# A change to a kernel

A Trainium2 kernel in raw Bass. Each change is traced through the code before it is run; then its result is given, and at the end why.

## The inputs

From the reference program:

~~~python
kernel_name = 'mk_decoder_preln_d1_seqx_r8_9d40ed'
~~~

The reference program's inputs, by name, type and shape:

~~~text
x: float32 [4, 512, 128]
ctx_1024: float32 [4, 77, 128]
L0_attn_w_norm_in: float32 [128]
L0_attn_conv_w: float32 [128, 4]
L0_attn_conv_b: float32 [128]
L0_attn_wq: float32 [128, 512]
L0_attn_wk: float32 [128, 512]
L0_attn_wv: float32 [128, 1024]
L0_attn_w_out: float32 [1024, 128]
L0_attn_w_spike: float32 [128, 512]
L0_attn_w_au: float32 [128, 64]
L0_attn_b_au: float32 [64]
L0_attn_w_ad: float32 [64, 512]
L0_attn_b_ad: float32 [512]
L0_attn_alpha_spike: float32 [1, 8, 64]
L0_attn_w_beta: float32 [128, 8]
L0_attn_b_beta: float32 [8]
L0_attn_beta_spike: float32 [1, 8, 64]
L0_attn_w_hn: float32 [8, 128]
L0_attn_w_u1: float32 [128, 64]
L0_attn_b_u1: float32 [64]
L0_attn_w_u2: float32 [64, 128]
L0_attn_b_u2: float32 [128]
L0_attn_w_ffn: float32 [128]
L0_attn_w_ff1: float32 [128, 512]
L0_attn_w_ff3: float32 [128, 512]
L0_attn_w_ff2: float32 [512, 128]
L0_xattn_Wq: float32 [128, 1024]
L0_xattn_bq: float32 [1024]
L0_xattn_Wk: float32 [128, 1024]
L0_xattn_bk: float32 [1024]
L0_xattn_Wv: float32 [128, 1024]
L0_xattn_bv: float32 [1024]
L0_xattn_Wo: float32 [1024, 128]
L0_xattn_bo: float32 [128]
L0_xattn_ln_gamma: float32 [128]
L0_xattn_ln_beta: float32 [128]
L0_ffn_k0: bool [256, 512]
L0_ffn_k1: bool [512, 512]
L0_ffn_k2: bool [512, 128]
L0_ffn_s0: float32 []
L0_ffn_s1: float32 []
L0_ffn_s2: float32 []
~~~

## The kernel

This version passes the check below. Parts that the changes do not touch are left out, as marked.

~~~python
from contextlib import ExitStack
import concourse.bass as bass
from concourse import mybir
P = 128
F32 = mybir.dt.float32
U32 = mybir.dt.uint32
U8 = mybir.dt.uint8
ACT = mybir.ActivationFunctionType
ALU = mybir.AluOpType
AX = mybir.AxisListType
VEC = {}
_at = 0
# ... lines 13 to 19 left out
def decoder_kernel(nc, x, ctx_in, vec_in, wq, wk, w_spike, wv, w_out, w_au, w_ad, w_beta, w_u1, w_u2,
                   w_ff1, w_ff3, w_ff2, Wq, Wk, Wv, Wo, k0, k1, k2, out):
    B, T, D = x.shape
# ... lines 23 to 25 left out
    HP = wq.shape[1] // P
    C = 64
    NC = T // C
    LEVELS = 6
# ... lines 30 to 33 left out
    S = ctx_in.shape[1]
# ... lines 35 to 37 left out
    with ctx:
# ... lines 39 to 42 left out
        banks = ctx.enter_context(nc.psum_tensor("banks", [P, 8 * 512], F32))
        bank = [banks[:, 512 * i:512 * i + 512] for i in range(8)]
# ... lines 45 to 236 left out
        xt_mm, xt_ok = sem("xt_mm"), sem("xt_ok")
# ... lines 238 to 242 left out
        ab_mm, zal_ok, al0_ok, alpha_ok = sem("ab_mm"), sem("zal_ok"), sem("al0_ok"), sem("alpha_ok")
# ... lines 244 to 253 left out
        NINV = LEVELS - 1
        NX = NINV - 1
# ... lines 256 to 325 left out
        with nc.Block() as block:
# ... lines 327 to 345 left out
            def _(gp):
# ... lines 347 to 425 left out
                def products(n):
# ... lines 427 to 430 left out
                    gp.wait_ge(alpha_ok, (n.c + 1) * HP)
# ... lines 432 to 448 left out
                def body(prev, cur, nxt, aft, aft2, gate, gate_old, scan, ramp):
# ... lines 450 to 456 left out
            def _(ve):
# ... lines 458 to 490 left out
                def scale_key(n):
                    ve.wait_ge(alpha_ok, (n.c + 1) * HP)
# ... lines 493 to 518 left out
                        by = tot_two[n.two][l].rearrange("p a (j s) -> p a j s", s=2)[:, :, :, 1:2]\
                            .broadcast_to([P, HP, W >> l, 1 << l])
                        ve.wait_ge(ks_ok, n.it * NKS + l)
                    ve.tensor_tensor(first, first, by, ALU.mult).then_inc(ks_ok, 1)
                def diagonal(n):
                    if n.it == 0:
                        ve.wait_ge(zeroed, NZERO)
                        ve.wait_ge(cleared, 2)
                    ve.tensor_tensor(EA[:, n.three, LEVELS], diag_out, eye.unsqueeze(1).broadcast_to([P, HP, C]), ALU.mult)\
                        .then_inc(aq_ok, 1)
                    ve.wait_ge(aq_ok, n.it + 1)
                def keep(n, l):
                    late = late_mask[:, l].rearrange("p (j t) -> p j t", t=1 << l).bitcast(U32).unsqueeze(1).unsqueeze(1)\
                        .broadcast_to([P, 2, HP, W >> l, 1 << l])
                    pair = EA[:, n.three].rearrange("p e a t -> p e (a t)")[:, l:LEVELS + 1:LEVELS - l]
                    kept = pair.rearrange("p x (a j s t) -> p x a j s t", a=HP, s=2, t=1 << l)[:, :, :, :, 1]
                    if l:
                        ve.wait_ge(e_ok, n.it * LEVELS + l)
                    ve.copy_predicated(kept, late, level_out(l).rearrange("p a x j t -> p x a j t")).then_inc(e_ok, 1)
                def add_x(n, l):
                    ve.wait_ge(x_mm, n.it * NX + l)
                    at_ = first_half(X, l)
                    ve.tensor_tensor(at_, at_, packed(psZX_half, l), ALU.add).then_inc(x_ok, 1)
                def add_xt(n, l):
                    ve.wait_ge(xt_mm, n.it * NINV + l)
                    at_ = second_half(XT[:, n.two], l)
                    ve.tensor_tensor(at_, at_, packed(psXT, l), ALU.add).then_inc(xt_ok, 1)
                def update(n, half):
                    ve.wait_ge(s_dec, n.it + 1)
                    ve.wait_ge(s_mm, n.it + 1)
                    heads = slice(2 * half, 2 * half + 2)
                    ve.tensor_tensor(state[:, n.b, heads, :], state[:, n.b, heads, :], value_out[:, heads], ALU.add)\
                        .then_inc(s_ok, 1)
                def spikes(g):
                    ve.wait_ge(fired, (g.c + 1) * C + 1)
                    if g.n >= 2:
                        ve.wait_ge(beta_mm, g.n - 1)
                    ve.tensor_scalar(by_chunk(spk[:, g.two]), g.tokens(aT[:, g.hp]), 1.0, None, ALU.is_gt)\
                        .then_inc(spk_ok, 1)
                def drive(g):
                    ve.wait_ge(ab_mm, g.n + 1)
                    ve.wait_ge(spk_ok, g.n + 1)
                    if g.n:
                        ve.wait_ge(al0_ok, g.n)
                    ve.scalar_tensor_tensor(zal, spk[:, g.two], v("alpha_spike", g.hp), psG[:, 0:B * C],
                                            ALU.mult, ALU.add).then_inc(zal_ok, 1)
                def alpha(g):
                    ve.wait_ge(al0_ok, g.n + 1)
                    ve.wait_ge(count_mm, g.n + 1)
                    ve.scalar_tensor_tensor(by_chunk_as(g, g.tokens(aT[:, g.hp])), counts_by_chunk(g), 0.0,
                                            by_chunk_as(g, by_chunk(al0)), ALU.is_equal, ALU.max).then_inc(alpha_ok, 1)
                def beta(g):
                    ve.wait_ge(be0_ok, g.n + 1)
                    if g.c >= 2:
                        ve.wait_ge(keys_ok, (g.c - 1) * B)
                    ve.scalar_tensor_tensor(counts_as(g, beta_ring[:, g.c % 2, g.hp]), counts(g), 0.0,
                                            counts_as(g, be0), ALU.is_gt, ALU.mult).then_inc(beta_ok, 1)
                def scale_out():
                    ve.wait_ge(wout_ld, 16)
                    for h in range(2 * HP):
                        ve.tensor_scalar(wout_sb[:, h, :], wout_sb[:, h, :], v("w_hn", h), None, ALU.mult)\
                            .then_inc(wout_ok, 1)
                def spike(t, h):
                    if t is not None and h % 2 == 0:
                        charge(ve, t + h // 2)
                    if t is not None and h % 2 == 1:
                        fire(ve, t + h // 2)
                def body(prev, cur, nxt, aft, aft2, gate, gate_old, scan, ramp):
                    for l in range(1, NINV + 1):
                        h = 6 * (l - 1)
                        if ramp == 0 and l != 3:
                            four_scales(1 + l // 4, (l % 4) // 2 if l < 4 else l - 4)
                        if ramp == 1 and l < 3:
                            four_scales(3, l - 1)
# ... lines 593 to 603 stand in the diff
                        spike(scan, h + 3)
                        if aft:
                            suffix(aft, l)
# ... lines 607 to 612 stand in the diff
                        if l == 2 and gate_old:
                            beta(gate_old)
                        if l == 3 and aft2:
                            scale_key(aft2)
                        if l == 4 and aft2:
                            scale_query(aft2)
                    spike(scan, 6 * NINV)
                    if cur:
                        update(cur, 0)
                        update(cur, 1)
                    if aft2:
                        prefix(aft2, 0)
                        suffix(aft2, 0)
                    spike(scan, 6 * NINV + 1)
# ... lines 627 to 634 stand in the diff
                    row_sums(k)
                ve.memset(neg_mem, 0.0).then_inc(fired, 1)
                ve.wait_ge(vec_in_ok, 16)
                ve.wait_ge(w_loaded, 16 * 9)
                ve.tensor_copy(wbeta_rep, wbeta_sb.rearrange("p (a b) -> p a b", b=2).unsqueeze(3)
                               .broadcast_to([P, HP, 2, DK])).then_inc(gate_w, 1)
                ve.wait_ge(masks, 2)
                for hp in range(HP):
                    ve.tensor_scalar(bspike_bd[:, hp, :], bdones[:, :], v("beta_spike", hp), None, ALU.mult)\
                        .then_inc(gate_w, 1)
                ve.wait_ge(masks, 2 + 3 * LEVELS)
                for l in range(LEVELS):
                    halves = mask[:, l, :].rearrange("p (x j s t) -> p x j s t", x=2, s=2, t=1 << l)[:, :, :, 1, :]
                    ve.tensor_tensor(late_mask[:, l].rearrange("p (j t) -> p j t", t=1 << l), halves[:, 0], halves[:, 1],
                                     ALU.add).then_inc(folded, 1)
                ve.wait_ge(eye_ok, 1)
                ve.tensor_tensor(eye, ident[:, 0:C], ident[:, C:2 * C], ALU.add).then_inc(folded, 1)
                ve.wait_ge(folded, NFOLD)
                first = [Gate(g) for g in range(HP)]
                keep_h(0)
                done = scan_to(10, 0)
                keep_au(0)
                done = scan_to(14, done)
                keep_h(1)
                done = scan_to(8, done)
                keep_au(1)
                done = scan_to(8, done)
                keep_h(2)
                done = scan_to(8, done)
                keep_au(2)
                done = scan_to(4, done)
                keep_h(3)
                done = scan_to(8, done)
                keep_au(3)
                done = scan_to(C - done, done)
                spikes(first[0])
                invert(0)
                drive(first[0])
                spikes(first[1])
                done = scan_to(2, done)
                alpha(first[0])
                for j in range(3):
                    scale(0, j)
                done = scan_to(1, done)
                beta(first[0])
                scale(0, 3)
                done = scan_to(2, done)
                drive(first[1])
                spikes(first[2])
                done = scan_to(2, done)
                alpha(first[1])
                for j in range(4, 7):
                    scale(0, j)
                done = scan_to(1, done)
                beta(first[1])
                scale(0, 7)
                done = scan_to(2, done)
                drive(first[2])
                spikes(first[3])
                done = scan_to(2, done)
                alpha(first[2])
                done = scan_to(5, done)
                beta(first[2])
                done = scan_to(4, done)
                drive(first[3])
                done = scan_to(2, done)
                alpha(first[3])
                done = scan_to(2 * C - done, done)
                invert(1)
                rounds(body)
            @block.tensor
            def _(pe):
                def turn_in(k):
                    pe.wait_ge(hn_ok, k + 1)
                    if k >= 2:
                        pe.wait_ge(h0_ok, k - 1)
                    for b in range(B):
                        last = pe.transpose(bank[6 + k % 2][:, b * PAIR:(b + 1) * PAIR], hn(k)[:, b], ident[:, :])
                    last.then_inc(hn_mm, 1)
                def turn_z(k):
                    pe.wait_ge(zn_ok, k + 1)
                    pe.wait_ge(qk_ok, NQK)
                    if k >= 2:
                        pe.wait_ge(zT_ok, k - 1)
                    for b in range(B):
                        last = pe.transpose(bank[6 + k % 2][:, b * PAIR:(b + 1) * PAIR], zn(k)[:, b], ident[:, :])
                    last.then_inc(zn_mm, 1)
                def convolve(k):
                    pe.wait_ge(h0_ok, k + 1)
                    if k == 0:
                        pe.wait_ge(consts, 6)
                        pe.wait_ge(cw_ok, PAD + 1)
                    if k >= 2:
                        pe.wait_ge(h_ok, k - 1)
                    for j in range(PAD + 1):
                        last = pe.matmul(bank[k % 2][:, :], conv_diag[:, j, :], h0T[:, :, k * PAIR + j:k * PAIR + j + PAIR],
                                         start=j == 0, stop=j == PAD)
                    last.then_inc(conv_mm, 1)
                def drive_in(n):
                    pe.wait_ge(h_ok, n // HP + 1)
                    if n >= HP:
                        pe.wait_ge(qk_ok, NQK)
                        pe.wait_ge(zT_ok, NPAIR)
                        if n >= HP + 2:
                            pe.wait_ge(sd_ok, n - 1)
                    pe.matmul(bank[drive_bank(n)][:, :], wsp_sb[:, n % HP, :], in_pair(hT[:, :], n // HP), start=True, stop=True)\
                        .then_inc(sd_mm, 1)
                def gate_in(k):
                    pe.wait_ge(h_ok, k + 1)
                    pe.wait_ge(sd_ok, HP)
                    if k:
                        pe.wait_ge(au_ok, k)
                    pe.matmul(bank[AU_BANK][0:R, :], wau_sb[:, :], in_pair(hT[:, :], k), start=True, stop=True).then_inc(au_mm, 1)
                def project(n, count=1):
                    for m in range(n, n + count):
                        k, j = m // NQK, m % NQK
                        if m < 2:
                            pe.wait_ge(sd_ok, m + 1)
                        else:
                            pe.wait_ge(sq_ok, m - 1)
                        pe.wait_ge(h_ok, k + 1)
                        pe.matmul(bank[project_bank(m)][:, :], (wq_sb if j < HP else wk_sb)[:, j % HP, :], in_pair(hT[:, :], k),
                                  start=True, stop=True).then_inc(qk_mm, 1)
                def sum_squares(k, h):
                    pe.wait_ge(sq_ok, k * NQK + GROUPS * h + GROUPS)
                    if k == 0 and h == 0:
                        pe.wait_ge(sd_ok, HP)
                        pe.wait_ge(pick_ok, 3)
                    if k == 1 and h == 0:
                        pe.wait_ge(nrm_ok, 1)
                    at = ROWS - norm_row(k, h)
                    for g, rows in enumerate(group_rows):
                        last = pe.matmul(bank[SS_BANK][rows, :], pick[:, at:at + ROWS], sq_buf[:, GROUPS * h + g, :],
                                         start=k <= 1 and h == 0, stop=k in (0, NPAIR - 1) and h == 1, skip_group_check=True)
                    last.then_inc(ss_mm, 1)
                def spread_norm(k, h):
                    pe.wait_ge(nrm_inv, 1 + (k > 0))
                    if k == 0:
                        pe.wait_ge(spread_ok, 1)
                        pe.wait_ge(h0_ok, NPAIR)
                        pe.wait_ge(h_ok, NPAIR)
                    else:
                        pe.wait_ge(zT_ok, NPAIR)
                    pe.wait_ge(nrm_ok, 1 + (k > 0))
                    pe.wait_ge(sq_ok, NQ_ALL if k else NQK)
                    if k or h:
                        pe.wait_ge(qk_ok, k * NQK + GROUPS * h)
                    at = DK * norm_row(k, h)
                    for g, rows in enumerate(group_rows):
                        last = pe.matmul(bank[spread_bank(k, g)][:, :], spread[rows, at:at + 2 * DK],
# ... lines 785 to 792 stand in the diff
                        pe.wait_ge(zeroed, NZERO)
                        pe.wait_ge(cleared, 2)
                        pe.wait_ge(folded, NFOLD)
                        pe.wait_ge(sd_ok, NSD)
                        pe.wait_ge(qk_ok, NQK)
                    pe.wait_ge(kq_ok, n.it * NKQ + l + 1)
                    if l == 0:
                        pe.wait_ge(keys_ok, n.it + 1)
                    else:
                        pe.wait_ge(ks_ok, n.it * NKS + l)
                    if n.it or l:
                        pe.wait_ge(e_ok, n.it * LEVELS + l)
                    if l == 0:
                        for head in crossed:
                            (rows, hp), (to, a) = from_head(*head), at_level(*head)
                            pe.matmul(diag_out[to, a], KS[rows, n.two, hp], qT[rows, hp, n.tok],
                                      start=True, stop=True)
                    late = KQ[:, n.four].rearrange("p x a (j s t) -> p a x j s t", s=2, t=1 << l)[:, :, :, :, 1, :]
                    for head in crossed:
                        (rows, hp), (to, a) = from_head(*head), at_level(*head)
                        last = pe.matmul(level_out(l)[to, a], KS[rows, n.two, hp], late[rows, hp],
                                         start=True, stop=True)
                    last.then_inc(lvl_mm, 1)
                def turn_start(n):
                    if n.it == 0:
                        pe.wait_ge(sd_ok, NSD)
                        pe.wait_ge(qk_ok, NQ_ALL)
                    pe.wait_ge(x_init, n.it + 1)
                    pe.wait_ge(x_ok, n.it * NX)
                    for head in by_time:
                        (rows, a), (to, q) = at_xt(*head), at_x(*head)
                        last = pe.matmul(x0_out[to, q], XT[rows, n.two, a], eye[rows], start=True, stop=True)
                    last.then_inc(x0_mm, 1)
                def turn_ks(n):
                    pe.wait_ge(ks_ok, (n.it + 1) * NKS)
                    if n.it >= 2:
                        pe.wait_ge(s_ok, (n.it - 1) * 2)
                        pe.wait_ge(s_mm, n.it - 1)
                    for head in crossed:
                        (rows, hp), (to, a) = from_head(*head), to_time(*head)
                        last = pe.matmul(ksn_out[to, a], KS[rows, n.two, hp], eye[rows], start=True, stop=True)
                    last.then_inc(ksn_mm, 1)
                def make_z(n, l):
                    pe.wait_ge(e_ok, n.it * LEVELS + l + 1)
                    if n.it == 0 and l == 1:
                        pe.wait_ge(qk_ok, NQ_ALL)
                    if l == 1:
                        pe.wait_ge(x0_ok, n.it + 1)
                    else:
                        pe.wait_ge(x_ok, n.it * NX + l - 1)
                    for head in by_time:
                        (rows, a), (_, q), (to, z) = at_level(*head), at_x(*head), at_z(*head)
                        last = pe.matmul(packed(psZX_half, l)[to, z], EA[rows, n.three, l, a], first_half(X, l)[rows, q],
                                         start=True, stop=True)
                    last.then_inc(z_mm, 1)
                def make_x(n, l):
                    pe.wait_ge(z_ok, n.it * NINV + l)
                    if l >= 2:
                        pe.wait_ge(xt_ok, n.it * NINV + l - 1)
                    for head in by_time:
                        (rows, a), (_, z), (to, q) = at_xt(*head), at_z(*head), at_x(*head)
                        last = pe.matmul(packed(psZX_half, l)[to, q], XT[rows, n.two, a],
                                         first_half(Z[:, l - 1], l)[rows, z], start=True, stop=True)
                    last.then_inc(x_mm, 1)
                def make_xt(n, l, gate, gate_old):
                    if l == 1 and gate_old:
                        pe.wait_ge(be0_ok, gate_old.n + 1)
                    if l == 5 and gate:
                        pe.wait_ge(zal_ok, gate.n + 1)
                    pe.wait_ge(z_ok, n.it * NINV + l)
                    if n.it or l >= 2:
                        pe.wait_ge(xt_ok, n.it * NINV + l - 1)
                    for head in straight:
                        (rows, a), (_, z) = at_xt(*head), at_z(*head)
                        last = pe.matmul(packed(psXT, l)[rows, a], Z[rows, l - 1, z],
                                         second_half(XT[:, n.two], l)[rows, a], start=True, stop=True)
                    last.then_inc(xt_mm, 1)
                def values(n):
                    pe.wait_ge(s_ok, n.it * 2)
                    pe.wait_ge(ksn_ok, min(n.it + 2, ROUNDS))
                    for par in range(2):
                        for half, to in enumerate(head_rows):
                            pe.matmul(value_out[to, 2 * par:2 * par + 2], hT[:, n.tok],
                                      wv_sb[:, half:HP:2, par, :], start=True, stop=False,
                                      skip_group_check=True)
                def correct(n):
                    pe.wait_ge(kq_ok, (n.it + 1) * NKQ)
                    for head in by_parity:
                        (rows, hp), (to, a) = from_head(*head), at_res(*head)
                        last = pe.matmul(value_out[to, a], KQ[rows, n.four, 0, hp],
                                         state[rows, n.b, hp, :], start=False, stop=True, skip_group_check=True)
                    last.then_inc(res_mm, 1)
                def solve(n):
                    pe.wait_ge(res_ok, n.it + 1)
                    pe.wait_ge(xt_ok, (n.it + 1) * NINV)
                    for head in by_time:
                        (rows, a), (_, r), (to, q) = at_xt(*head), at_res(*head), at_x(*head)
                        last = pe.matmul(value_out[to, q], XT[rows, n.two, a], res[rows, r, :],
                                         start=True, stop=True)
                    last.then_inc(u_mm, 1)
                def read_state(n, swap):
                    pe.wait_ge(kq_ok, (n.it + 1) * NKQ)
                    if swap:
                        pe.wait_ge(o_half, n.it + 1)
                    elif n.it:
                        pe.wait_ge(yout_ok, n.it * 2)
                    for s in range(2):
                        for par in range(2):
                            hp = 2 * ((par + swap) % 2) + s
                            (rows, hp), (to, a) = from_head(par, hp), to_time(par, hp)
                            last = pe.matmul(o_out[to, a], KQ[rows, n.four, 1, hp], state[rows, n.b, hp, :],
                                             start=s == 0 and not swap, stop=False, skip_group_check=True)
                    last.then_inc(o_old if swap else o_half, 1)
                def spike_counts(g, aft=None):
                    if aft:
                        pe.wait_ge(e_ok, aft.it * LEVELS + 4)
                    if g.n:
                        pe.wait_ge(beta_ok, g.n)
                    pe.wait_ge(spk_ok, g.n + 1)
                    pe.matmul(counts(g), bdones[:, :], counts_as(g, spk[:, g.two]), start=True, stop=True).then_inc(count_mm, 1)
                def spike_sums(g):
                    pe.wait_ge(spk_ok, g.n + 1)
                    if g.n == 0:
                        pe.wait_ge(au_ok, NPAIR)
                        pe.wait_ge(padded, 2)
                    if g.n:
                        pe.wait_ge(beta_ok, g.n)
                    pe.matmul(psG[:, 0:B * C], wad_sb[:, g.hp, :], g.tokens(auT_all), start=True, stop=True)\
                        .then_inc(ab_mm, 1)
                def beta_sums(g):
                    pe.wait_ge(alpha_ok, g.n + 1)
                    if g.n == 0:
                        pe.wait_ge(gate_w, 1 + HP)
                    pe.matmul(psG[:, 0:B * C], wbeta_rep[:, g.hp].rearrange("p a b -> p (a b)"), g.tokens(hT[:, :]),
                              start=True, stop=False, skip_group_check=True)
                    pe.matmul(psG[:, 0:B * C], bspike_bd[:, g.hp, :], spk[:, g.two],
                              start=False, stop=True, skip_group_check=True).then_inc(beta_mm, 1)
                def read_chunk(n):
                    pe.wait_ge(e_ok, (n.it + 1) * LEVELS)
                    pe.wait_ge(o_old, n.it + 1)
                    pe.wait_ge(u_ok, n.it + 1)
                    for head in halves:
                        (rows, o), (_, a), (_, q) = to_time(*head), at_level(*head), at_x(*head)
                        last = pe.matmul(o_out[rows, o], EA[rows, n.three, LEVELS, a], U[rows, q, :],
                                         start=False, stop=True, skip_group_check=True)
                    last.then_inc(o_mm, 1)
                def write_state(n):
                    pe.wait_ge(ksn_ok, n.it + 1)
                    pe.wait_ge(u_ok, n.it + 1)
                    for head in crossed:
                        (to, hp), (rows, a), (_, q) = from_head(*head), to_time(*head), at_x(*head)
                        last = pe.matmul(value_out[to, hp], KSn[rows, n.two, a], U[rows, q, :],
                                         start=True, stop=True)
                    last.then_inc(s_mm, 1)
                def turn_out(n):
                    pe.wait_ge(on_ok, n.it + 1)
                    for a in range(HP):
                        last = pe.transpose(turned[:, a, :], On[:, a, :], ident[:, :])
                    last.then_inc(yout_mm, 1)
                def body(prev, cur, nxt, aft, aft2, gate, gate_old, scan, ramp):
                    for l in range(1, NINV + 1):
                        if ramp == 0 and l != 3:
                            spread_norm(1 + l // 4, (l % 4) // 2 if l < 4 else l - 4)
                            drive_in(2 * HP + 2 * (l - 1 - l // 4))
                            drive_in(2 * HP + 2 * (l - 1 - l // 4) + 1)
                        if ramp == 1 and l < 3:
                            spread_norm(3, l - 1)
                        if nxt:
                            make_z(nxt, l)
                        if l == 1 and gate_old:
                            beta_sums(gate_old)
                        if l == 2 and nxt:
                            turn_ks(nxt)
                        if cur:
                            if l == 3:
                                values(cur)
                            if l == 4:
                                solve(cur)
                            if l == 5:
                                read_state(cur, 0)
                                write_state(cur)
                                read_state(cur, 1)
                        if nxt and l < NINV:
# ... lines 976 to 989 stand in the diff
                            turn_out(prev)
                    if aft:
                        turn_start(aft)
                    if cur:
                        read_chunk(cur)
                    if aft2:
                        level(aft2, 0)
                first = [Gate(g) for g in range(HP)]
                pe.wait_ge(eye_ok, 1)
                for _ in range(7):
                    pe.matmul(bank[0][:, :], ident[:, :], ident[:, :].unsqueeze(1).broadcast_to([P, B, P]), start=True, stop=True)
                turn_in(0)
                pe.wait_ge(w_loaded, 16 * 9)
                convolve(0)
                for n in range(HP):
                    drive_in(n)
                gate_in(0)
                project(0, 2)
                turn_in(1)
                convolve(1)
                project(2, 2)
                turn_in(2)
                gate_in(1)
                convolve(2)
                project(4, 2)
                turn_in(3)
                convolve(3)
                gate_in(2)
                project(6, 2)
                sum_squares(0, 0)
                gate_in(3)
                sum_squares(0, 1)
                project(8, 2)
                spike_counts(first[0])
                spike_sums(first[0])
                project(10, 1)
                spread_norm(0, 0)
                beta_sums(first[0])
                project(11, 2)
                spike_counts(first[1])
                spike_sums(first[1])
                spread_norm(0, 1)
                project(13, 1)
                beta_sums(first[1])
                sum_squares(1, 0)
                project(14, 2)
                spike_counts(first[2])
                spike_sums(first[2])
                turn_z(0)
                turn_z(1)
                beta_sums(first[2])
                sum_squares(1, 1)
                turn_z(2)
                turn_z(3)
                spike_counts(first[3])
                spike_sums(first[3])
                project(16, 5)
                sum_squares(2, 0)
                project(21, 4)
                sum_squares(2, 1)
                project(25, 5)
                sum_squares(3, 0)
                project(30, 2)
                drive_in(HP)
                drive_in(HP + 1)
                sum_squares(3, 1)
                drive_in(HP + 2)
                drive_in(HP + 3)
                rounds(body)
            @block.scalar
            def _(ac):
                def square_rows(k):
                    ac.wait_ge(mean_ok, k + 1)
                    for b in range(B):
# ... lines 1064 to 1127 left out
                def copy_z(n, l):
                    ac.wait_ge(z_mm, n.it * NINV + l)
# ... lines 1130 to 1142 left out
                def copy_start(n):
                    ac.wait_ge(x0_mm, n.it + 1)
                    ac.copy(X, x0_out).then_inc(x0_ok, 1)
                def keep_ks(n):
                    ac.wait_ge(ksn_mm, n.it + 1)
                    ac.copy(KSn[:, n.two], ksn_out).then_inc(ksn_ok, 1)
                def fade(n):
                    ac.wait_ge(dec_ok, n.it + 1)
                    ac.wait_ge(o_old, n.it + 1)
                    for hp in range(HP):
                        last = ac.activation(state[:, n.b, hp, :], state[:, n.b, hp, :], ACT.Copy,
                                             scale=decay[:, n.b, hp:hp + 1])
                    last.then_inc(s_dec, 1)
                def keep_res(n):
                    ac.wait_ge(res_mm, n.it + 1)
                    ac.copy(res, value_out).then_inc(res_ok, 1)
                def keep_u(n):
                    ac.wait_ge(u_mm, n.it + 1)
                    ac.copy(U, value_out).then_inc(u_ok, 1)
                def square(n, a):
                    if a == 0:
                        ac.wait_ge(o_mm, n.it + 1)
                        if n.it:
                            ac.wait_ge(rr_ok, n.it)
                            ac.wait_ge(yout_mm, n.it)
                    done = ac.activation(On[:, a, :], o_out[:, a], ACT.Square, scale=DV ** -0.5,
                                         accum_out=ms[:, 0, a:a + 1])
                    if a == HP - 1:
                        done.then_inc(o_sq, 1)
                def normalise(n):
                    ac.wait_ge(rr_ok, n.it + 1)
                    for a in range(HP):
                        last = ac.activation(On[:, a, :], o_out[:, a], ACT.Copy, scale=ms[:, 1, a:a + 1])
                    last.then_inc(on_ok, 1)
                def soft_alpha(g):
                    ac.wait_ge(zal_ok, g.n + 1)
                    if g.n:
                        ac.wait_ge(alpha_ok, g.n)
                    ac.activation(al0, zal, ACT.Sigmoid, bias=v("b_ad", g.hp)).then_inc(al0_ok, 1)
                def soft_beta(g):
                    ac.wait_ge(beta_mm, g.n + 1)
                    if g.n:
                        ac.wait_ge(beta_ok, g.n)
                    ac.activation(be0, psG[:, 0:B * C], ACT.Sigmoid, bias=v("b_beta", g.hp)).then_inc(be0_ok, 1)
                def keep_out(n):
                    ac.wait_ge(yout_mm, n.it + 1)
                    for par, dst in enumerate((qT, kT)):
                        ac.copy(dst[:, :, n.tok].rearrange("p (x s) t -> p s x t", s=2),
                                turned[:, 2 * par:2 * par + 2].rearrange("p s (x t) -> p s x t", x=2))\
                            .then_inc(yout_ok, 1)
                def body(prev, cur, nxt, aft, aft2, gate, gate_old, scan, ramp):
                    for l in range(1, NINV + 1):
                        if ramp == 0 and l != 3:
                            keep_drive(2 * HP + 2 * (l - 1 - l // 4))
                            keep_drive(2 * HP + 2 * (l - 1 - l // 4) + 1)
                        if nxt:
                            copy_z(nxt, l)
                        if l == 1 and gate_old:
                            soft_beta(gate_old)
                        if l == 1 and prev:
                            square(prev, 0)
                            square(prev, 1)
                        if l == 2 and nxt:
                            keep_ks(nxt)
                        if l == 2 and prev:
                            square(prev, 2)
                            square(prev, 3)
                        if l == 3 and prev:
                            normalise(prev)
                        if l == 3 and cur:
                            keep_res(cur)
                        if l == 4 and cur:
                            keep_u(cur)
                        if l == 4 and aft:
# ... lines 1217 to 1226 stand in the diff
                ac.wait_ge(consts, 2)
                ac.activation(nrm[:, 0:1], half[:, 0:1], ACT.Sigmoid)
                square_rows(0)
                square_rows(1)
                square_rows(2)
                taps()
                normal(0)
                square_rows(3)
                keep_h0(0)
                centred(0)
                stairs()
                soft_conv(0)
                for n in range(HP):
                    keep_drive(n)
                normal(1)
                soft_au(0)
                keep_qk(0, 2)
                keep_h0(1)
                normal(2)
                soft_conv(1)
                keep_qk(2, 2)
                keep_h0(2)
                normal(3)
                soft_au(1)
                soft_conv(2)
                keep_qk(4, 2)
                keep_h0(3)
                soft_conv(3)
                soft_au(2)
                keep_qk(6, 2)
                soft_au(3)
                centred(1)
                norm_root(0)
                keep_qk(8, 2)
                soft_alpha(first[0])
                keep_qk(10, 1)
                soft_beta(first[0])
                keep_qk(11, 2)
                soft_alpha(first[1])
                keep_qk(13, 1)
                soft_beta(first[1])
                keep_qk(14, 2)
                soft_alpha(first[2])
                centred(2)
                keep_z(0)
                soft_beta(first[2])
                centred(3)
                keep_z(1)
                keep_z(2)
                soft_alpha(first[3])
                keep_z(3)
                keep_qk(16, 16)
                norm_root(1)
                for n in range(HP, 2 * HP):
                    keep_drive(n)
                rounds(body)
        late = gates[:, :, :, :].rearrange("p g a t -> p (g a t)")
        late_at, used[0] = [0], rows_start
        def late_region(shape):
            return region(shape, late, late_at)
        wff1_sb = late_region([FT * P])
        wff3_sb = late_region([FT * P])
        wff2_sb = late_region([FT, D])
        Wq_sb = late_region([XP, P])
        Wk_sb = late_region([XP, P])
        Wv_sb = late_region([XP * P])
        Wo_sb = late_region([XP, D])
        N0 = k0.shape[1]
        F2 = N0 // P
        w0_sb = late_region([2, N0])
        w1_sb = late_region([F2, k1.shape[1]])
        w2_sb = late_region([F2, D])
        k0_sb = late_region([2 * N0 // 4]).bitcast(U8).rearrange("p (a n) -> p a n", a=2)
        k1_sb = late_region([F2 * k1.shape[1] // 4]).bitcast(U8).rearrange("p (a n) -> p a n", a=F2)
# ... lines 1301 to 1312 left out
        sq, cen, gate, y1, n0, x1, n1 = [region([T]) for _ in range(7)]
# ... lines 1314 to 1353 left out
        with nc.Block() as block:
# ... lines 1355 to 1664 left out
            def _(ac):
# ... lines 1666 to 1681 left out
                def front_gate(b):
# ... lines 1683 to 1685 left out
                    ac.activation(gate, bank[5][:, :], ACT.Sigmoid, bias=v("b_u2")).then_inc(gate_ok, 1)
# ... lines 1687 to 1794 left out
            def _(ve):
# ... lines 1796 to 1805 left out
                def front_y1(b):
                    ve.wait_ge(gate_ok, b + 1)
                    ve.wait_ge(at_mm, b + 1)
                    ve.tensor_tensor(gate, gate, bank[4][:, :], ALU.mult).then_inc(gated, 1)
                    ve.wait_ge(gated, b + 1)
                    ve.tensor_tensor(y1, gate, zT[:, row(b)], ALU.add).then_inc(y1_ok, 1)
# ... lines 1812 to 1940 left out
~~~

## The check

Each version is built for the chip and then run in the instruction-level simulator with its race detector on. The run must end, and the outputs must be finite and agree with the reference within bounds. A version can fail by a data race, a semaphore race, a deadlock, NaN or inf, wrong values, a read of memory that it has not written, or a refusal by the build. The simulator fills memory that was never written with NaN and refuses most reads of bytes that still belong to an earlier tile. The race detector takes semaphore waits and drains, with what follows from them, as order. Queue order serves between TensorE's matmuls and transposes, except in the row-tile case below; on another engine it does not order a compute instruction's write after an earlier compute instruction's read, whatever the distance. It also counts as data races, when nothing orders them, two engines on one PSUM bank and 32-partition quadrant, reads included; two matmuls from different row tiles of one tiling mode into one bank and quadrant; and two Pool instructions in which different Q7 cores both read or both write the same 16 partitions, the cores being counted from each operand's start partition. A wait on an engine's compute instruction covers its earlier compute instructions. Most reads of SBUF or PSUM bytes last written under another tensor's name are refused, padding included.

## Change 1, to the kernel above

~~~diff
--- before.py
+++ after.py
@@ -593,11 +593,9 @@
                         spike(scan, h)
                         if nxt and l < NINV:
                             add_x(nxt, l)
+                        if l == 5 and gate:
+                            alpha(gate)
                         spike(scan, h + 1)
-                        if nxt:
-                            add_xt(nxt, l)
-                        if l == 4 and gate:
-                            drive(gate)
                         spike(scan, h + 2)
                         if aft:
                             prefix(aft, l)
@@ -607,6 +605,10 @@
                         spike(scan, h + 4)
                         if aft:
                             keep(aft, l)
+                        if nxt:
+                            add_xt(nxt, l)
+                        if l == 4 and gate:
+                            drive(gate)
                         spike(scan, h + 5)
                         if l == 1 and gate:
                             spikes(gate)
@@ -627,8 +629,6 @@
                     if aft2:
                         diagonal(aft2)
                         keep(aft2, 0)
-                    if gate:
-                        alpha(gate)
                     if cur and cur.it == ROUNDS - 2:
                         scale_out()
                 for k in range(NPAIR):
@@ -785,8 +785,8 @@
                                          nrm_e[rows, :], start=True, stop=True)
                     last.then_inc(bc_mm, 1)
                 def level(n, l, gate=None, gate_old=None):
-                    if l == 1 and gate_old:
-                        pe.wait_ge(alpha_ok, gate_old.n + 1)
+                    if l == 5 and gate:
+                        pe.wait_ge(alpha_ok, gate.n + 1)
                     if l == 3 and gate_old:
                         pe.wait_ge(beta_ok, gate_old.n + 1)
                     if n.it == 0 and l == 0:
@@ -976,14 +976,14 @@
                             make_x(nxt, l)
                         if l == 4 and gate and gate.n <= HP:
                             spike_counts(gate)
+                        if l == 4 and gate and gate.n > HP:
+                            spike_counts(gate, aft)
+                        if aft:
+                            level(aft, l, gate, gate_old)
                         if l == 4 and gate:
                             spike_sums(gate)
                         if nxt:
                             make_xt(nxt, l, gate, gate_old)
-                        if l == 4 and gate and gate.n > HP:
-                            spike_counts(gate, aft)
-                        if aft:
-                            level(aft, l, gate, gate_old)
                         if l == 3 and cur:
                             correct(cur)
                         if l == 3 and prev:
@@ -1217,10 +1217,10 @@
                             start_xt(aft)
                         if l == 4 and prev:
                             keep_out(prev)
+                        if l == 5 and gate:
+                            soft_alpha(gate)
                         if l == 5 and cur:
                             fade(cur)
-                        if l == 5 and gate:
-                            soft_alpha(gate)
                     if aft:
                         copy_start(aft)
                 first = [Gate(g) for g in range(HP)]
~~~

### Trace

1. The diff, hunk by hunk.
- Vector body: `alpha(gate)` is inserted at l == 5 after `add_x`; `add_xt(nxt, l)` and `drive(gate)` leave that place. Touches `psXT`, `psG`, `counts`, `aT`, `alpha_ok`, `xt_ok`, `zal_ok`.
- Vector body: `add_xt` and `drive` come back after `keep(aft, l)`.
- Vector tail: `alpha(gate)` after `keep(aft2, 0)` is removed.
- `level`: the `alpha_ok` wait moves from l == 1 on `gate_old` to l == 5 on `gate`.
- Tensor body: `spike_counts(gate, aft)` and `level(aft, l)` go ahead of `spike_sums` and `make_xt`.
- Scalar body: `soft_alpha(gate)` goes ahead of `fade(cur)`.

2. Does the l == 5 wait close a cycle? TensorE stops in `level(aft, 5)` at `alpha_ok >= gate.n + 1`. `alpha(gate)` needs `count_mm` (TensorE, l == 4) and `al0_ok`. `soft_alpha` follows `copy_z(nxt, 5)`, which needs `make_z(nxt, 5)`, issued ahead of `level(aft, 5)`; it also needs `zal_ok` from `drive` at l == 4. `drive` needs `ab_mm` from `spike_sums` at l == 4, also earlier. No cycle there.

3. Does the level/`make_xt` swap close one? At l = 3 TensorE issues `make_x`, `level(aft, 3)`, `make_xt`; Vector does `add_x`, prefix, suffix, `keep`, then `add_xt`. Both engines keep the same order. At l = 4 `make_x(nxt, 4)` waits for `xt_ok >= n.it * NINV + 3`, met by the end of Vector's l = 3. No deadlock.

4. `counts` bank: `spike_counts(gate, aft)` waits for `e_ok` of four keeps, so it appears to share a bank with the levels. `level(aft, 5)` now waits for `alpha_ok`, which closes alpha's read. The removed l == 1 wait: `beta_sums(gate_old)` has already done `pe.wait_ge(alpha_ok, g.n + 1)` on the same queue at l == 1. Closed by that line. Level 3 still waits for `beta_ok`.

5. Which bank holds `psG`? Its allocation is left out. `make_xt` waits at l == 1 for `be0_ok` (the Scalar read of `psG`) and at l == 5 for `zal_ok` (the Vector read of `psG`), though its operands `Z` and `XT` come from neither. These waits serve only if `psXT` and `psG` share a bank. The Trainium skill's PSUM page says that two engines on the same bank and quadrant collide, even at different columns.

6. `spike_sums` at l == 4 writes `psG`; the last reader of `psXT` is `add_xt(nxt, 3)`. `make_x(nxt, 4)`, earlier on TensorE, waited for that `xt_ok`. Closed. `drive` reads `psG` after `add_xt(nxt, 4)`, whose `xt_mm` wait covers `make_xt(nxt, 4)`; `make_xt(nxt, 5)` then waits for `zal_ok`. Closed.

7. `beta_sums(gate_old)` at l == 1 of the next round writes `psG`. The last Vector reader of the bank is `add_xt(nxt, 5)` of the round before. Formerly `alpha(gate)` stood at the round's end, after that read, so the `alpha_ok` wait covered it. Now Vector at l == 5 runs `alpha`, prefix, suffix, `keep(aft, 5)`, and only then `add_xt(nxt, 5)`. The `alpha_ok` wait covers nothing after alpha.

8. Does another wait cover it? After `make_xt(nxt, 5)`, TensorE does:
- `turn_start(aft)`: `x_init` and `x_ok >= n.it * NX`, the latter reaching `add_x(nxt, 4)`.
- `read_chunk(cur)`: `e_ok`, `o_old`, `u_ok` for cur.
- `level(aft2, 0)`: `kq_ok`, `keys_ok`, and `e_ok >= n.it * LEVELS`, whose last increment is `keep(aft, 5)`, now ahead of `add_xt(nxt, 5)`.
- next round `make_z(., 1)`: an old `e_ok`, and `x0_ok` from `copy_start`, which waits only for `x0_mm`.
- `beta_sums`: `alpha_ok`.

The printed Scalar steps between (`soft_alpha`, `fade`) wait for `zal_ok`, `alpha_ok`, `dec_ok`, `o_old`. The first `xt_ok` wait follows in `make_x`/`make_xt`, where `xt_ok >= n.it * NINV` comes after `beta_sums`. So the read is left unordered.

9. A middle trip: with nxt.it = 5, `add_xt` lifts `xt_ok` from 29 to 30; no TensorE wait for 30 precedes the next `beta_sums`. In the first trip without nxt no such read exists; every later round with nxt and a following `gate_old` has it.

10. `soft_alpha` before `fade`: neither touches the other's operands (`zal`, `al0` against `state`, `decay`). No harm.

11. Weighing: no deadlock follows, and the arithmetic order stays. The fault is the TensorE write of `psG` by `beta_sums` against the Vector read of `psXT` by `add_xt(., 5)`, with the shared bank inferred from the waits in `make_xt`. The forecast is a data race, a PSUM bank conflict.

Verdict before the run: it fails with a data race (chance of passing: 19 in 100).

### Result

The version failed with a data race.

~~~text
PsumBankConflict: PSUM bank conflict (core 0): PE WRITE(banks) and the earlier DVE READ(banks) both use PSUM bank 5, partitions 0-31, and nothing orders them: the earlier instruction is DVE instruction #494 and engine PE is only synchronized with DVE instructions through #493.
Prior Instruction I-1974 : DVE TensorTensor wait:S[xt_mm]>=5 out=[dt.float32@work_set+6700:[[13800, 128], [64, 4], [1, 32]]] in=[dt.float32@work_set+6700:[[13800, 128], [64, 4], [1, 32]], dt.float32@banks_set+2816:[[4096, 128], [1, 128]]] op=AluOpType.add  update:S[xt_ok]++1
Current Instruction I-6946 :  PE Matmult wait:S[alpha_ok]>=7 out=[dt.float32@banks_set+2560:[[4096, 128], [1, 256]]] in=[dt.float32@hT_set+64:[[2048, 128], [512, 4], [1, 64]], dt.float32@work_set+768:[[13800, 128], [1, 128]]] start_tensor_calc=True stop_tensor_calc=False tile_size=(128, 128) tile_position=(0, 0) 
~~~

## Trying a fix

Steps 7 and 8 found it. Prior I-1974 is `add_xt` (xt_mm>=5: it 0, l 5), reading at 2816; current I-6946 is `beta_sums` (alpha_ok>=7: g.n 6), writing at 2560. Both are bank 5. TensorE needs that round's last `xt_ok` before `beta_sums`.

~~~diff
--- before.py
+++ after.py
@@ -961,4 +961,6 @@
                             make_z(nxt, l)
                         if l == 1 and gate_old:
+                            if cur:
+                                pe.wait_ge(xt_ok, (cur.it + 1) * NINV)
                             beta_sums(gate_old)
                         if l == 2 and nxt:
~~~

The previous round's `nxt` is likely this round's `cur`, so the wait asks for 5 after it 0 and covers `add_xt(., 5)`; `soft_beta` follows through `beta_mm`. That read needs only `make_xt`, already issued, so no cycle appears. Later `xt_ok` increments come after newly issued matmuls. The remaining risk is a second fault among the moved lines in later rounds or in left-out bank placements, but `spike_sums`, `drive` and the counts reads look ordered. Chance of passing: 86 in 100.

The patched version passed the check.

The run confirms that ordering `add_xt(., 5)` before `beta_sums` cures the fault; the patched version was not run on a chip. Every part of the change stays. What is given up is the chance for `beta_sums`, and the TensorE instructions queued behind it, to start before that read ends. The try says that the read needs only `make_xt`; on its in-order engine it also needs the Vector steps before it, such as `alpha(gate)` and `keep(aft, 5)`. That their waits close no cycle rests partly on the run, since `prefix` and `suffix` are not printed whole. That `nxt` becomes `cur` was inferred, since `rounds` is left out. Putting `add_xt` ahead of `keep(aft, 5)` would by the printed lines also serve where `aft2` runs, through the `e_ok` wait in `level(aft2, 0)`; that was not run.

## Why change 1 failed

The check and the Trainium skill's PSUM page both go by bank and quadrant, so disjoint columns do not excuse two engines left unordered. In the first kernel `alpha(gate)` stood at the end of the Vector round, after `add_xt`, and the `alpha_ok` wait covered that read as well. Where `aft2` runs, the `e_ok` wait in `level(aft2, 0)` covered it too, until `add_xt` was moved behind `keep(aft, 5)`.

By that page a TensorE write that overlaps a VectorE read in one bank and quadrant raises `PSUM_COLLISION`, and the colliding read mostly returns wrong data, so the outputs on a chip could be wrong if the two overlap; this was not run on a chip.

The trace in hindsight. The forecast was right. Steps 7 and 8 decided it; step 7 holds, and so does what step 8 concludes. Step 5 inferred the shared bank, whose allocation is left out; the message settles it. Step 4's shared bank for `counts` is likewise a guess, which the message does not settle. Step 8 could not see who raises `kq_ok` and `keys_ok`; synchronization only through #493 shows that nothing unseen covered the read. Step 8 also names `make_x` with `make_xt` as the first `xt_ok` wait, but at l == 1 `make_x` has none (`if l >= 2`); the wait is in `make_xt` alone, still after `beta_sums`. Step 9's 29 to 30 recounts as 5 * 5 + 5 = 30; the reported pair is the n.it = 0 case.

To carry over. When a semaphore's producer moves earlier on its engine, or another instruction moves behind it, list the instructions that the producer now precedes and check whether a consumer of that semaphore relied on it to cover their reads or writes, including those of other columns in the same PSUM bank and quadrant.
